# A change to a kernel

A Trainium2 kernel in Tile for eight cores. Each change is traced through the code before it is run; then its result is given, and at the end why.

## The inputs

From the reference program:

~~~python
kernel_name = 'mk_xattn_seq_d1_seqx_r4_088bf2'
~~~

The reference program's inputs, by name, type and shape, before any split over the cores:

~~~text
x: bfloat16 [8, 112, 320]
ctx_2048: bfloat16 [8, 375, 512]
fside_S_0: bfloat16 [112]
L0_xattn_W_q: bfloat16 [320, 320]
L0_xattn_W_k: bfloat16 [512, 320]
L0_xattn_W_v: bfloat16 [512, 320]
L0_xattn_W_k_ip: bfloat16 [512, 320]
L0_xattn_W_v_ip: bfloat16 [512, 320]
L0_xattn_W_out: bfloat16 [320, 320]
L0_xattn_b_out: bfloat16 [320]
~~~

## The kernel

This version passes the check below.

~~~python
import numpy as np
import ml_dtypes
from concourse import mybir
BF = mybir.dt.bfloat16
F32 = mybir.dt.float32
ACT = mybir.ActivationFunctionType
ALU = mybir.AluOpType
AX = mybir.AxisListType
B, S, C, T, E = 8, 112, 320, 375, 512
H, DH, NT = 20, 16, 4
TX = T - NT
CCH = [(0, 128), (128, 128), (256, 64)]
TCH = [(0, 128), (128, 128), (256, 115)]
TROW = [128, 128, 119]
CORES = ("core_a", "core_b", "hbm")
def input_shard_spec():
    return {"x": (CORES, None, None), "ctx_2048": (CORES, None, None)}
def _consts():
    m = np.zeros((128, 128 + 2 + 8 + 20), np.float32)
    m[:, :128] = np.eye(128)
    p = np.arange(128)
    m[:, 128] = 0.25 * ((p // 16) % 2 == 0)
    m[:, 129] = 0.25 * ((p // 16) % 2 == 1)
    m[p, 130 + p // 16] = 1.0
    return m
def kernel(tc, ins, outs):
    nc = tc.nc
    x, ctx, fs = ins["x"], ins["ctx_2048"], ins["fside_S_0"]
    wq, wk, wv = ins["L0_xattn_W_q"], ins["L0_xattn_W_k"], ins["L0_xattn_W_v"]
    wki, wvi, wo, bo = (ins["L0_xattn_W_k_ip"], ins["L0_xattn_W_v_ip"],
                        ins["L0_xattn_W_out"], ins["L0_xattn_b_out"])
    out = outs[0]
    cst_d = nc.inline_tensor(_consts().astype(ml_dtypes.bfloat16), name="cst")
    with tc.sbuf_pool(name="sb", bufs=1) as sb, tc.psum_pool(name="ps", bufs=1) as ps:
        def st(shape, dt, name):
            return sb.tile(shape, dt, name=name)
        def pt(tag, shape, dt=F32):
            return ps.tile(shape, dt, tag=tag, name=tag)
        cst = st([128, 158], BF, "cst_s")
        ident = cst[:, 0:128]
        cx = st([128, 3, E], BF, "cx")
        xs = st([S, C], BF, "xs")
        wqs = st([128, 3, C], BF, "wqs")
        wos = st([128, 3, C], BF, "wos")
        wks = st([128, 4, C], BF, "wks")
        wvs = st([128, 4, C], BF, "wvs")
        wkis = st([128, 4, C], BF, "wkis")
        wvis = st([128, 4, C], BF, "wvis")
        fss = st([S, 1], BF, "fss")
        bos = st([S, C], BF, "bos")
        for i in range(3):
            n = TROW[i]
            nc.sync.dma_start(out=cx[0:n, i, :], in_=ctx[0, i * 128:i * 128 + n, :])
        nc.scalar.dma_start(out=cst[:], in_=cst_d[:, :])
        nc.scalar.dma_start(out=xs[:], in_=x[0])
        r4 = lambda w: w[:, :].rearrange("(c p) f -> p c f", p=128)
        nc.sync.dma_start(out=wks[:], in_=r4(wk))
        nc.scalar.dma_start(out=wqs[:, 0:2, :], in_=wq[0:256, :].rearrange("(c p) f -> p c f", p=128))
        nc.scalar.dma_start(out=wqs[0:64, 2, :], in_=wq[256:320, :])
        nc.sync.dma_start(out=wvs[:], in_=r4(wv))
        nc.scalar.dma_start(out=wkis[:], in_=r4(wki))
        nc.sync.dma_start(out=wvis[:], in_=r4(wvi))
        nc.scalar.dma_start(out=wos[:, 0:2, :], in_=wo[0:256, :].rearrange("(c p) f -> p c f", p=128))
        nc.scalar.dma_start(out=wos[0:64, 2, :], in_=wo[256:320, :])
        nc.sync.dma_start(out=fss[:], in_=fs[:].unsqueeze(1))
        nc.sync.dma_start(out=bos[:], in_=bo[:].unsqueeze(0).broadcast_to([S, C]))
        textT = st([128, 4, T], BF, "textT")
        xT = st([128, 3, S], BF, "xT")
        for c in range(4):
            p = pt(f"S{c % 3}", [128, T], BF)
            for i in range(3):
                n = TROW[i]
                nc.tensor.transpose(p[:, i * 128:i * 128 + n], cx[0:n, i, c * 128:(c + 1) * 128], ident[0:n, 0:n])
            (nc.vector.tensor_copy if c % 2 else nc.scalar.copy)(textT[:, c, :], p[:])
        p = pt("A0", [128, 3, S], BF)
        for j, (o, n) in enumerate(CCH):
            nc.tensor.transpose(p[0:n, j, :], xs[:, o:o + n], ident[0:S, 0:S])
        nc.vector.tensor_copy(xT[:, 0:2, :], p[:, 0:2, :])
        nc.vector.tensor_copy(xT[0:64, 2, :], p[0:64, 2, :])
        qT = st([128, 3, S], BF, "qT")
        qB = st([128, 3, 4 * S], BF, "qB")
        kT = st([128, 3, TX], BF, "kT")
        nc.gpsimd.memset(qB[:], 0.0)
        for j, (o, n) in enumerate(CCH):
            p = pt("A1", [128, S])
            for k, (ko, kn) in enumerate(CCH):
                nc.tensor.matmul(p[0:n, :], lhsT=wqs[0:kn, k, o:o + n], rhs=xT[0:kn, k, :], start=k == 0, stop=k == 2)
            nc.scalar.copy(qT[0:n, j, :], p[0:n, :])
            for a in range(0, n, 32):
                pr = (a // 32) % 2
                for eo in range(2):
                    hs = (2 * pr + eo) * S
                    nc.vector.tensor_scalar(qB[a:a + 32, j, hs:hs + S], p[a:a + 32, :],
                                            cst[a:a + 32, 128 + eo:129 + eo], None, ALU.mult)
        for j, (o, n) in enumerate(CCH):
            p = pt(f"Y{j}", [128, TX])
            for c in range(4):
                nc.tensor.matmul(p[0:n, :], lhsT=wks[:, c, o:o + n], rhs=textT[:, c, 0:TX], start=c == 0, stop=c == 3)
            nc.scalar.copy(kT[0:n, j, :], p[0:n, :])
        G = st([128, 3, TX], BF, "G")
        VA = st([128, 3, H, DH + 1 + NT], BF, "VA")
        nc.gpsimd.memset(VA[:, :, :, DH:DH + 1], 1.0)
        n2p = pt("A0", [128, NT])
        ipsq = st([128, 4, NT], BF, "ipsq")
        ones = st([128, 128], BF, "ones")
        nc.gpsimd.memset(ones[:], 1.0)
        ipn = st([128, NT], F32, "ipn")
        nc.vector.tensor_tensor(ipsq[:], textT[:, :, TX:T], textT[:, :, TX:T], ALU.mult)
        for c in range(4):
            nc.tensor.matmul(n2p[:], lhsT=ones[:], rhs=ipsq[:, c, :], start=c == 0, stop=c == 3)
        nc.vector.tensor_scalar(ipn[:], n2p[:], 1e-24, None, ALU.max)
        cm = st([128, 80], F32, "cm")
        nc.gpsimd.memset(cm[:], -0.5)
        ipr = st([128, NT], F32, "ipr")
        nc.gpsimd.tensor_tensor(ipr[:], ipn[:], cm[:, 0:NT], ALU.pow)
        for i in range(3):
            o, n = TCH[i]
            p = pt(f"S{i}", [128, T - o])
            for c in range(4):
                nc.tensor.matmul(p[0:n, :], lhsT=textT[:, c, o:o + n], rhs=textT[:, c, o:T], start=c == 0, stop=c == 3)
            nc.vector.tensor_copy(G[0:n, i, o:o + n], p[0:n, 0:n])
            if i < 2:
                nc.scalar.mul(G[0:n, i, o + n:TX], p[0:n, n:TX - o], 2.0)
            nc.vector.scalar_tensor_tensor(
                VA[0:n, i, :, DH + 1:], p[0:n, TX - o:].unsqueeze(1).broadcast_to([n, H, NT]), 0.5,
                ipr[0:n, :].unsqueeze(1).broadcast_to([n, H, NT]), ALU.mult, ALU.mult)
        for i in range(3):
            o, n = TCH[i]
            p = pt(f"Y{i}", [128, C])
            for c in range(4):
                nc.tensor.matmul(p[0:n, :], lhsT=textT[:, c, o:o + n], rhs=wvs[:, c, :], start=c == 0, stop=c == 3)
            nc.vector.tensor_copy(VA[0:n, i, :, 0:DH], p[0:n, :].rearrange("p (h d) -> p h d", h=H))
        kB = st([128, 3, 32], BF, "kB")
        vB = st([128, 3, 80], BF, "vB")
        nc.gpsimd.memset(vB[:], 0.0)
        ipa = st([S, H, NT], F32, "ipa")
        vw = st([80, C], BF, "vw")
        for w, dst in ((wkis, 0), (wvis, 1)):
            p = pt("A0", [128, 3, NT])
            for j, (o, n) in enumerate(CCH):
                for c in range(4):
                    nc.tensor.matmul(p[0:n, j, :], lhsT=w[:, c, o:o + n], rhs=textT[:, c, TX:T], start=c == 0, stop=c == 3)
            for j, (o, n) in enumerate(CCH):
                nh = n // DH
                if dst == 0:
                    d = kB[0:n, j, 0:nh * NT]
                else:
                    d = vB[0:n, j, 32 * j:32 * j + nh * NT]
                nc.vector.tensor_tensor(
                    d.rearrange("p (h m) -> p h m", m=NT),
                    p[0:n, j, :].unsqueeze(1).broadcast_to([n, nh, NT]),
                    cst[0:n, 130:130 + nh].unsqueeze(2).broadcast_to([n, nh, NT]), ALU.mult)
        p = pt("A0", [S, 80])
        for j, (o, n) in enumerate(CCH):
            w = n // DH * NT
            nc.tensor.matmul(p[:, 32 * j:32 * j + w], lhsT=qT[0:n, j, :], rhs=kB[0:n, j, 0:w], start=True, stop=True)
        nc.vector.tensor_scalar(ipa[:].rearrange("p h m -> p (h m)"), p[:], 0.25, None, ALU.mult)
        p = pt("A1", [80, C])
        for j, (o, n) in enumerate(CCH):
            nc.tensor.matmul(p[:], lhsT=vB[0:n, j, :], rhs=wos[0:n, j, :], start=j == 0, stop=j == 2)
        nc.scalar.copy(vw[:], p[:])
        xb = st([S, C], F32, "xb")
        nc.gpsimd.tensor_tensor(xb[:], xs[:], bos[:], ALU.add)
        txt = st([S, H, DH], BF, "txt")
        pip = st([S, H, NT], BF, "pip")
        W4 = 4 * S
        def small(h0, nh, a, a0):
            def t(name, shape):
                return st(shape, F32, f"{name}{h0}")
            rD = t("rD", [S, nh, 1])
            nc.vector.reciprocal(rD[:], a[0:S, a0:a0 + nh, DH:DH + 1])
            nc.vector.tensor_tensor(txt[:, h0:h0 + nh, :], a[0:S, a0:a0 + nh, 0:DH],
                                    rD[:].broadcast_to([S, nh, DH]), ALU.mult)
            n1 = t("n1", [S, nh, 1])
            nc.vector.tensor_tensor(n1[:], a[0:S, a0:a0 + nh, 21:22], rD[:], ALU.mult)
            nc.vector.tensor_tensor(n1[:], n1[:], rD[:], ALU.mult)
            nc.vector.tensor_scalar(n1[:], n1[:], 1e-24, None, ALU.max)
            n2 = t("n2", [S, nh, 1])
            nc.gpsimd.tensor_tensor(n2[:], n1[:], cm[0:S, 0:nh].unsqueeze(2), ALU.pow)
            sm = t("sm", [S, nh, NT])
            nc.vector.tensor_tensor(n2[:], n2[:], rD[:], ALU.mult)
            nc.vector.tensor_tensor(sm[:], a[0:S, a0:a0 + nh, 17:21], n2[:].broadcast_to([S, nh, NT]), ALU.mult)
            nc.vector.tensor_tensor(sm[:], sm[:], ipa[:, h0:h0 + nh, :], ALU.add)
            mx = t("mx", [S, nh])
            nc.vector.tensor_reduce(mx[:], sm[:], AX.X, ALU.max)
            nc.vector.tensor_tensor(sm[:], sm[:], mx[:].unsqueeze(2).broadcast_to([S, nh, NT]), ALU.subtract)
            nc.scalar.activation(sm[:], sm[:], ACT.Exp)
            dn = t("dn", [S, nh])
            nc.vector.tensor_reduce(dn[:], sm[:], AX.X, ALU.add)
            nc.vector.reciprocal(dn[:], dn[:])
            nc.vector.tensor_scalar(dn[:], dn[:], fsf[:, 0:1], None, ALU.mult)
            nc.vector.tensor_tensor(pip[:, h0:h0 + nh, :], sm[:], dn[:].unsqueeze(2).broadcast_to([S, nh, NT]), ALU.mult)
        fsf = st([S, 1], F32, "fsf")
        nc.vector.tensor_copy(fsf[:], fss[:])
        eall = st([128, 5, 3, W4 + 16], BF, "eall")
        pall = st([128, 5, 3, W4 + 16], BF, "pall")
        nc.gpsimd.memset(eall[:, :, :, W4:], 0.0)
        nc.gpsimd.memset(pall[:, :, :, W4:], 0.0)
        for q in range(5):
            j, base = q // 2, 64 * (q % 2)
            es, pss = [], []
            for i in range(3):
                o, n = TCH[i]
                p = pt(f"S{i}", [128, W4])
                nc.tensor.matmul(p[0:n, :], lhsT=kT[base:base + 64, j, o:o + n], rhs=qB[base:base + 64, j, :], start=True, stop=True)
                e = eall[:, q, i, :]
                nc.scalar.activation(e[0:n, 0:W4], p[0:n, :], ACT.Exp)
                es.append(e)
            for jj in range(3):
                oj, nj = TCH[jj]
                p = pt(f"Y{jj}", [128, W4])
                for i in range(jj + 1):
                    n = TCH[i][1]
                    nc.tensor.matmul(p[0:nj, :], lhsT=G[0:n, i, oj:oj + nj], rhs=es[i][0:n, 0:W4], start=i == 0, stop=i == jj)
                pp = pall[:, q, jj, :]
                nc.vector.tensor_tensor(pp[0:nj, 0:W4], es[jj][0:nj, 0:W4], p[0:nj, :], ALU.mult)
                pss.append(pp)
            a = pt(f"A{q % 2}", [128, 4, 22])
            for h in range(4):
                for i in range(3):
                    n = TCH[i][1]
                    nc.tensor.matmul(a[:, h, 0:21], lhsT=es[i][0:n, h * S:h * S + 128], rhs=VA[0:n, i, 4 * q + h, :], start=i == 0, stop=i == 2)
            for h in range(4):
                for i in range(3):
                    n = TCH[i][1]
                    nc.tensor.matmul(a[:, h, 21:22], lhsT=pss[i][0:n, h * S:h * S + 128], rhs=ones[0:n, 0:1], start=i == 0, stop=i == 2)
            small(4 * q, 4, a, 0)
        txtT = st([128, 3, S], BF, "txtT")
        pipT = st([80, S], BF, "pipT")
        p = pt("S0", [128, 4, S], BF)
        tf = txt[:].rearrange("p h d -> p (h d)")
        for j, (o, n) in enumerate(CCH):
            nc.tensor.transpose(p[0:n, j, :], tf[:, o:o + n], ident[0:S, 0:S])
        nc.vector.tensor_copy(txtT[:, 0:2, :], p[:, 0:2, :])
        nc.vector.tensor_copy(txtT[0:64, 2, :], p[0:64, 2, :])
        p2 = pt("S1", [80, S], BF)
        nc.tensor.transpose(p2[:], pip[:].rearrange("p h m -> p (h m)"), ident[0:S, 0:S])
        nc.scalar.copy(pipT[:], p2[:])
        po = pt("S2", [S, C])
        for j, (o, n) in enumerate(CCH):
            nc.tensor.matmul(po[:], lhsT=txtT[0:n, j, :], rhs=wos[0:n, j, :], start=j == 0, stop=False)
        nc.tensor.matmul(po[:], lhsT=pipT[:], rhs=vw[:], start=False, stop=True)
        mine = st([S, C], BF, "mine")
        nc.vector.tensor_tensor(mine[:], po[:], xb[:], ALU.add)
        every = st([S, 8, C], BF, "every")
        with tc.collective(replica_groups=[list(range(8))], shared_outs=[every[:]], sems=1) as cc:
            (recv,) = cc.sems
            cc.remote_dma_broadcast_einops(every[:], mine[:], remote_sem=recv, repeat="R p f -> S p R f")
            cc.wait_inc(recv, 16, acquire=[every[:]])
        nc.sync.dma_start(out=out.rearrange("b s c -> s b c"), in_=every[:])
~~~

## The check

Each version is built for the chip and then run in the instruction-level simulator with its race detector on. The run must end, and the outputs must be finite and agree with the reference within bounds. A version can fail by a data race, a semaphore race, a deadlock, NaN or inf, wrong values, a read of memory that it has not written, or a refusal by the build. The simulator fills memory that was never written with NaN and refuses most reads of bytes that still belong to an earlier tile. Tile gives a tile its slot at its first write; tiles of one tag take their slots in the order in which the code first writes them, while other ready work may be reordered; a deadlock over slots is found when the kernel is built.

## Change 1, to the kernel above

~~~diff
--- before.py
+++ after.py
@@ -6,17 +6,24 @@
 ACT = mybir.ActivationFunctionType
 ALU = mybir.AluOpType
 AX = mybir.AxisListType
-B, S, C, T, E = 8, 112, 320, 375, 512
+ET = mybir.EngineType
+S, C, T, E = 112, 320, 375, 512
 H, DH, NT = 20, 16, 4
 TX = T - NT
-CCH = [(0, 128), (128, 128), (256, 64)]
+TP = 384
 TCH = [(0, 128), (128, 128), (256, 115)]
 TROW = [128, 128, 119]
+COFF = [0, 128, 192]
 CORES = ("core_a", "core_b", "hbm")
+BANK = 2048
+W4 = 4 * S
+QP = W4 + 16
+OP = 8 * S + 16
+LNS = float(2.0 ** 24)
 def input_shard_spec():
     return {"x": (CORES, None, None), "ctx_2048": (CORES, None, None)}
 def _consts():
-    m = np.zeros((128, 128 + 2 + 8 + 20), np.float32)
+    m = np.zeros((128, 140), np.float32)
     m[:, :128] = np.eye(128)
     p = np.arange(128)
     m[:, 128] = 0.25 * ((p // 16) % 2 == 0)
@@ -31,12 +38,15 @@
                         ins["L0_xattn_W_out"], ins["L0_xattn_b_out"])
     out = outs[0]
     cst_d = nc.inline_tensor(_consts().astype(ml_dtypes.bfloat16), name="cst")
+    V, A, P, M = nc.vector, nc.scalar, nc.gpsimd, nc.tensor
     with tc.sbuf_pool(name="sb", bufs=1) as sb, tc.psum_pool(name="ps", bufs=1) as ps:
         def st(shape, dt, name):
             return sb.tile(shape, dt, name=name)
-        def pt(tag, shape, dt=F32):
-            return ps.tile(shape, dt, tag=tag, name=tag)
-        cst = st([128, 158], BF, "cst_s")
+        cnt = [0]
+        def pt(bank, shape, dt=F32):
+            cnt[0] += 1
+            return ps.tile(shape, dt, name=f"ps{cnt[0]}", tag=f"ps{cnt[0]}", offset=bank * BANK)
+        cst = st([128, 140], BF, "cst_s")
         ident = cst[:, 0:128]
         cx = st([128, 3, E], BF, "cx")
         xs = st([S, C], BF, "xs")
@@ -48,200 +58,247 @@
         wvis = st([128, 4, C], BF, "wvis")
         fss = st([S, 1], BF, "fss")
         bos = st([S, C], BF, "bos")
+        warm = st([128, 512], BF, "warm")
+        tiny = st([128, 1], F32, "tiny")
+        textT = st([128, 4, TP], BF, "textT")
+        xT = st([128, 3, S], BF, "xT")
+        qT = st([128, 3, S], BF, "qT")
+        qB = st([128, 3, 2, S], BF, "qB")
+        kT = st([128, 3, TP], BF, "kT")
+        G = st([128, 3, TX], BF, "G")
+        VA = st([128, 3, H, DH + 1 + NT], BF, "VA")
+        ones = st([128, 128], BF, "ones")
+        eall = st([128, 3, 3, OP], BF, "eall")
+        pall = st([128, 5, 3, QP], BF, "pall")
+        kB = st([128, 3, 32], BF, "kB")
+        vB = st([128, 3, 80], BF, "vB")
+        r4 = lambda w: w[:, :].rearrange("(c p) f -> p c f", p=128)
+        nc.scalar.dma_start(out=cst[:], in_=cst_d[:, :])
         for i in range(3):
             n = TROW[i]
             nc.sync.dma_start(out=cx[0:n, i, :], in_=ctx[0, i * 128:i * 128 + n, :])
-        nc.scalar.dma_start(out=cst[:], in_=cst_d[:, :])
-        nc.scalar.dma_start(out=xs[:], in_=x[0])
-        r4 = lambda w: w[:, :].rearrange("(c p) f -> p c f", p=128)
-        nc.sync.dma_start(out=wks[:], in_=r4(wk))
-        nc.scalar.dma_start(out=wqs[:, 0:2, :], in_=wq[0:256, :].rearrange("(c p) f -> p c f", p=128))
-        nc.scalar.dma_start(out=wqs[0:64, 2, :], in_=wq[256:320, :])
+        nc.scalar.dma_start(out=wks[:], in_=r4(wk))
+        nc.sync.dma_start(out=xs[:], in_=x[0])
+        nc.sync.dma_start(out=wqs[:, 0:2, :], in_=wq[0:256, :].rearrange("(c p) f -> p c f", p=128))
+        nc.sync.dma_start(out=wqs[64:128, 2, :], in_=wq[256:320, :])
         nc.sync.dma_start(out=wvs[:], in_=r4(wv))
-        nc.scalar.dma_start(out=wkis[:], in_=r4(wki))
+        nc.sync.dma_start(out=wkis[:], in_=r4(wki))
         nc.sync.dma_start(out=wvis[:], in_=r4(wvi))
-        nc.scalar.dma_start(out=wos[:, 0:2, :], in_=wo[0:256, :].rearrange("(c p) f -> p c f", p=128))
-        nc.scalar.dma_start(out=wos[0:64, 2, :], in_=wo[256:320, :])
+        nc.sync.dma_start(out=wos[:, 0:2, :], in_=wo[0:256, :].rearrange("(c p) f -> p c f", p=128))
+        nc.sync.dma_start(out=wos[64:128, 2, :], in_=wo[256:320, :])
         nc.sync.dma_start(out=fss[:], in_=fs[:].unsqueeze(1))
         nc.sync.dma_start(out=bos[:], in_=bo[:].unsqueeze(0).broadcast_to([S, C]))
-        textT = st([128, 4, T], BF, "textT")
-        xT = st([128, 3, S], BF, "xT")
-        for c in range(4):
-            p = pt(f"S{c % 3}", [128, T], BF)
+        V.memset(warm[:], 0.0)
+        V.memset(tiny[:], 1.0)
+        P.memset(wqs[0:64, 2, :], 0.0)
+        P.memset(textT[:, :, T:TP], 0.0)
+        P.memset(ones[:], 1.0)
+        P.memset(vB[:], 0.0)
+        P.memset(VA[:, :, :, DH:DH + 1], 1.0)
+        P.memset(eall[:, 0:2, :, 8 * S:], 0.0)
+        P.memset(eall[:, 2, :, W4:W4 + 16], 0.0)
+        P.memset(pall[:, :, :, W4:], 0.0)
+        P.memset(wos[0:64, 2, :], 0.0)
+        with tc.manual_schedule(engines={ET.PE, ET.Activation, ET.DVE}):
+            A.activation(tiny[:], tiny[:], ACT.Ln)
+            A.activation(tiny[:], tiny[:], ACT.Exp)
+            wp = pt(7, [128, 512])
+            for _ in range(6):
+                M.matmul(wp[:], lhsT=warm[:, 0:128], rhs=warm[:], start=True, stop=True)
             for i in range(3):
                 n = TROW[i]
-                nc.tensor.transpose(p[:, i * 128:i * 128 + n], cx[0:n, i, c * 128:(c + 1) * 128], ident[0:n, 0:n])
-            (nc.vector.tensor_copy if c % 2 else nc.scalar.copy)(textT[:, c, :], p[:])
-        p = pt("A0", [128, 3, S], BF)
-        for j, (o, n) in enumerate(CCH):
-            nc.tensor.transpose(p[0:n, j, :], xs[:, o:o + n], ident[0:S, 0:S])
-        nc.vector.tensor_copy(xT[:, 0:2, :], p[:, 0:2, :])
-        nc.vector.tensor_copy(xT[0:64, 2, :], p[0:64, 2, :])
-        qT = st([128, 3, S], BF, "qT")
-        qB = st([128, 3, 4 * S], BF, "qB")
-        kT = st([128, 3, TX], BF, "kT")
-        nc.gpsimd.memset(qB[:], 0.0)
-        for j, (o, n) in enumerate(CCH):
-            p = pt("A1", [128, S])
-            for k, (ko, kn) in enumerate(CCH):
-                nc.tensor.matmul(p[0:n, :], lhsT=wqs[0:kn, k, o:o + n], rhs=xT[0:kn, k, :], start=k == 0, stop=k == 2)
-            nc.scalar.copy(qT[0:n, j, :], p[0:n, :])
-            for a in range(0, n, 32):
-                pr = (a // 32) % 2
-                for eo in range(2):
-                    hs = (2 * pr + eo) * S
-                    nc.vector.tensor_scalar(qB[a:a + 32, j, hs:hs + S], p[a:a + 32, :],
-                                            cst[a:a + 32, 128 + eo:129 + eo], None, ALU.mult)
-        for j, (o, n) in enumerate(CCH):
-            p = pt(f"Y{j}", [128, TX])
-            for c in range(4):
-                nc.tensor.matmul(p[0:n, :], lhsT=wks[:, c, o:o + n], rhs=textT[:, c, 0:TX], start=c == 0, stop=c == 3)
-            nc.scalar.copy(kT[0:n, j, :], p[0:n, :])
-        G = st([128, 3, TX], BF, "G")
-        VA = st([128, 3, H, DH + 1 + NT], BF, "VA")
-        nc.gpsimd.memset(VA[:, :, :, DH:DH + 1], 1.0)
-        n2p = pt("A0", [128, NT])
-        ipsq = st([128, 4, NT], BF, "ipsq")
-        ones = st([128, 128], BF, "ones")
-        nc.gpsimd.memset(ones[:], 1.0)
-        ipn = st([128, NT], F32, "ipn")
-        nc.vector.tensor_tensor(ipsq[:], textT[:, :, TX:T], textT[:, :, TX:T], ALU.mult)
-        for c in range(4):
-            nc.tensor.matmul(n2p[:], lhsT=ones[:], rhs=ipsq[:, c, :], start=c == 0, stop=c == 3)
-        nc.vector.tensor_scalar(ipn[:], n2p[:], 1e-24, None, ALU.max)
-        cm = st([128, 80], F32, "cm")
-        nc.gpsimd.memset(cm[:], -0.5)
-        ipr = st([128, NT], F32, "ipr")
-        nc.gpsimd.tensor_tensor(ipr[:], ipn[:], cm[:, 0:NT], ALU.pow)
-        for i in range(3):
-            o, n = TCH[i]
-            p = pt(f"S{i}", [128, T - o])
-            for c in range(4):
-                nc.tensor.matmul(p[0:n, :], lhsT=textT[:, c, o:o + n], rhs=textT[:, c, o:T], start=c == 0, stop=c == 3)
-            nc.vector.tensor_copy(G[0:n, i, o:o + n], p[0:n, 0:n])
-            if i < 2:
-                nc.scalar.mul(G[0:n, i, o + n:TX], p[0:n, n:TX - o], 2.0)
-            nc.vector.scalar_tensor_tensor(
-                VA[0:n, i, :, DH + 1:], p[0:n, TX - o:].unsqueeze(1).broadcast_to([n, H, NT]), 0.5,
-                ipr[0:n, :].unsqueeze(1).broadcast_to([n, H, NT]), ALU.mult, ALU.mult)
-        for i in range(3):
-            o, n = TCH[i]
-            p = pt(f"Y{i}", [128, C])
-            for c in range(4):
-                nc.tensor.matmul(p[0:n, :], lhsT=textT[:, c, o:o + n], rhs=wvs[:, c, :], start=c == 0, stop=c == 3)
-            nc.vector.tensor_copy(VA[0:n, i, :, 0:DH], p[0:n, :].rearrange("p (h d) -> p h d", h=H))
-        kB = st([128, 3, 32], BF, "kB")
-        vB = st([128, 3, 80], BF, "vB")
-        nc.gpsimd.memset(vB[:], 0.0)
-        ipa = st([S, H, NT], F32, "ipa")
-        vw = st([80, C], BF, "vw")
-        for w, dst in ((wkis, 0), (wvis, 1)):
-            p = pt("A0", [128, 3, NT])
-            for j, (o, n) in enumerate(CCH):
+                p = pt(i, [128, 4, 128], BF)
                 for c in range(4):
-                    nc.tensor.matmul(p[0:n, j, :], lhsT=w[:, c, o:o + n], rhs=textT[:, c, TX:T], start=c == 0, stop=c == 3)
-            for j, (o, n) in enumerate(CCH):
-                nh = n // DH
-                if dst == 0:
-                    d = kB[0:n, j, 0:nh * NT]
-                else:
-                    d = vB[0:n, j, 32 * j:32 * j + nh * NT]
-                nc.vector.tensor_tensor(
-                    d.rearrange("p (h m) -> p h m", m=NT),
-                    p[0:n, j, :].unsqueeze(1).broadcast_to([n, nh, NT]),
-                    cst[0:n, 130:130 + nh].unsqueeze(2).broadcast_to([n, nh, NT]), ALU.mult)
-        p = pt("A0", [S, 80])
-        for j, (o, n) in enumerate(CCH):
-            w = n // DH * NT
-            nc.tensor.matmul(p[:, 32 * j:32 * j + w], lhsT=qT[0:n, j, :], rhs=kB[0:n, j, 0:w], start=True, stop=True)
-        nc.vector.tensor_scalar(ipa[:].rearrange("p h m -> p (h m)"), p[:], 0.25, None, ALU.mult)
-        p = pt("A1", [80, C])
-        for j, (o, n) in enumerate(CCH):
-            nc.tensor.matmul(p[:], lhsT=vB[0:n, j, :], rhs=wos[0:n, j, :], start=j == 0, stop=j == 2)
-        nc.scalar.copy(vw[:], p[:])
-        xb = st([S, C], F32, "xb")
-        nc.gpsimd.tensor_tensor(xb[:], xs[:], bos[:], ALU.add)
-        txt = st([S, H, DH], BF, "txt")
-        pip = st([S, H, NT], BF, "pip")
-        W4 = 4 * S
-        def small(h0, nh, a, a0):
-            def t(name, shape):
-                return st(shape, F32, f"{name}{h0}")
-            rD = t("rD", [S, nh, 1])
-            nc.vector.reciprocal(rD[:], a[0:S, a0:a0 + nh, DH:DH + 1])
-            nc.vector.tensor_tensor(txt[:, h0:h0 + nh, :], a[0:S, a0:a0 + nh, 0:DH],
-                                    rD[:].broadcast_to([S, nh, DH]), ALU.mult)
-            n1 = t("n1", [S, nh, 1])
-            nc.vector.tensor_tensor(n1[:], a[0:S, a0:a0 + nh, 21:22], rD[:], ALU.mult)
-            nc.vector.tensor_tensor(n1[:], n1[:], rD[:], ALU.mult)
-            nc.vector.tensor_scalar(n1[:], n1[:], 1e-24, None, ALU.max)
-            n2 = t("n2", [S, nh, 1])
-            nc.gpsimd.tensor_tensor(n2[:], n1[:], cm[0:S, 0:nh].unsqueeze(2), ALU.pow)
-            sm = t("sm", [S, nh, NT])
-            nc.vector.tensor_tensor(n2[:], n2[:], rD[:], ALU.mult)
-            nc.vector.tensor_tensor(sm[:], a[0:S, a0:a0 + nh, 17:21], n2[:].broadcast_to([S, nh, NT]), ALU.mult)
-            nc.vector.tensor_tensor(sm[:], sm[:], ipa[:, h0:h0 + nh, :], ALU.add)
-            mx = t("mx", [S, nh])
-            nc.vector.tensor_reduce(mx[:], sm[:], AX.X, ALU.max)
-            nc.vector.tensor_tensor(sm[:], sm[:], mx[:].unsqueeze(2).broadcast_to([S, nh, NT]), ALU.subtract)
-            nc.scalar.activation(sm[:], sm[:], ACT.Exp)
-            dn = t("dn", [S, nh])
-            nc.vector.tensor_reduce(dn[:], sm[:], AX.X, ALU.add)
-            nc.vector.reciprocal(dn[:], dn[:])
-            nc.vector.tensor_scalar(dn[:], dn[:], fsf[:, 0:1], None, ALU.mult)
-            nc.vector.tensor_tensor(pip[:, h0:h0 + nh, :], sm[:], dn[:].unsqueeze(2).broadcast_to([S, nh, NT]), ALU.mult)
-        fsf = st([S, 1], F32, "fsf")
-        nc.vector.tensor_copy(fsf[:], fss[:])
-        eall = st([128, 5, 3, W4 + 16], BF, "eall")
-        pall = st([128, 5, 3, W4 + 16], BF, "pall")
-        nc.gpsimd.memset(eall[:, :, :, W4:], 0.0)
-        nc.gpsimd.memset(pall[:, :, :, W4:], 0.0)
-        for q in range(5):
-            j, base = q // 2, 64 * (q % 2)
-            es, pss = [], []
+                    M.transpose(p[:, c, 0:n], cx[0:n, i, c * 128:(c + 1) * 128], ident[0:n, 0:n])
+                (A.copy if i == 1 else V.tensor_copy)(textT[:, :, i * 128:i * 128 + n], p[:, :, 0:n])
+            n2p = pt(3, [128, NT])
+            ipsq = st([128, 4, NT], BF, "ipsq")
+            V.tensor_tensor(ipsq[:], textT[:, :, TX:T], textT[:, :, TX:T], ALU.mult)
+            gps = []
             for i in range(3):
                 o, n = TCH[i]
-                p = pt(f"S{i}", [128, W4])
-                nc.tensor.matmul(p[0:n, :], lhsT=kT[base:base + 64, j, o:o + n], rhs=qB[base:base + 64, j, :], start=True, stop=True)
-                e = eall[:, q, i, :]
-                nc.scalar.activation(e[0:n, 0:W4], p[0:n, :], ACT.Exp)
-                es.append(e)
-            for jj in range(3):
-                oj, nj = TCH[jj]
-                p = pt(f"Y{jj}", [128, W4])
-                for i in range(jj + 1):
-                    n = TCH[i][1]
-                    nc.tensor.matmul(p[0:nj, :], lhsT=G[0:n, i, oj:oj + nj], rhs=es[i][0:n, 0:W4], start=i == 0, stop=i == jj)
-                pp = pall[:, q, jj, :]
-                nc.vector.tensor_tensor(pp[0:nj, 0:W4], es[jj][0:nj, 0:W4], p[0:nj, :], ALU.mult)
-                pss.append(pp)
-            a = pt(f"A{q % 2}", [128, 4, 22])
-            for h in range(4):
-                for i in range(3):
-                    n = TCH[i][1]
-                    nc.tensor.matmul(a[:, h, 0:21], lhsT=es[i][0:n, h * S:h * S + 128], rhs=VA[0:n, i, 4 * q + h, :], start=i == 0, stop=i == 2)
-            for h in range(4):
-                for i in range(3):
-                    n = TCH[i][1]
-                    nc.tensor.matmul(a[:, h, 21:22], lhsT=pss[i][0:n, h * S:h * S + 128], rhs=ones[0:n, 0:1], start=i == 0, stop=i == 2)
-            small(4 * q, 4, a, 0)
-        txtT = st([128, 3, S], BF, "txtT")
-        pipT = st([80, S], BF, "pipT")
-        p = pt("S0", [128, 4, S], BF)
-        tf = txt[:].rearrange("p h d -> p (h d)")
-        for j, (o, n) in enumerate(CCH):
-            nc.tensor.transpose(p[0:n, j, :], tf[:, o:o + n], ident[0:S, 0:S])
-        nc.vector.tensor_copy(txtT[:, 0:2, :], p[:, 0:2, :])
-        nc.vector.tensor_copy(txtT[0:64, 2, :], p[0:64, 2, :])
-        p2 = pt("S1", [80, S], BF)
-        nc.tensor.transpose(p2[:], pip[:].rearrange("p h m -> p (h m)"), ident[0:S, 0:S])
-        nc.scalar.copy(pipT[:], p2[:])
-        po = pt("S2", [S, C])
-        for j, (o, n) in enumerate(CCH):
-            nc.tensor.matmul(po[:], lhsT=txtT[0:n, j, :], rhs=wos[0:n, j, :], start=j == 0, stop=False)
-        nc.tensor.matmul(po[:], lhsT=pipT[:], rhs=vw[:], start=False, stop=True)
-        mine = st([S, C], BF, "mine")
-        nc.vector.tensor_tensor(mine[:], po[:], xb[:], ALU.add)
+                p = pt(4 + i, [128, T - o])
+                gps.append(p)
+                for c in range(4):
+                    M.matmul(p[0:n, :], lhsT=textT[:, c, o:o + n], rhs=textT[:, c, o:T], start=c == 0, stop=c == 3)
+                V.tensor_copy(G[0:n, i, o:o + n], p[0:n, 0:n])
+                if i < 2:
+                    A.mul(G[0:n, i, o + n:TX], p[0:n, n:TX - o], 2.0)
+                if i == 0:
+                    for c in range(4):
+                        M.matmul(n2p[:], lhsT=ones[:], rhs=ipsq[:, c, :], start=c == 0, stop=c == 3)
+                    ipn = st([128, NT], F32, "ipn")
+                    V.tensor_scalar(ipn[:], n2p[:], 1e-24, None, ALU.max)
+                    ipl = st([128, NT], F32, "ipl")
+                    A.activation(ipl[:], ipn[:], ACT.Ln, scale=LNS)
+                    ipr = st([128, NT], F32, "ipr")
+                    A.activation(ipr[:], ipl[:], ACT.Exp, scale=-0.5)
+                V.scalar_tensor_tensor(
+                    VA[0:n, i, :, DH + 1:], p[0:n, TX - o:].unsqueeze(1).broadcast_to([n, H, NT]), 2048.0,
+                    ipr[0:n, :].unsqueeze(1).broadcast_to([n, H, NT]), ALU.mult, ALU.mult)
+            def kt(j):
+                p = pt(4 + j, [128, TP])
+                for c in range(4):
+                    M.matmul(p[:], lhsT=wks[:, c, COFF[j]:COFF[j] + 128], rhs=textT[:, c, :], start=c == 0, stop=c == 3)
+                (A.copy if j != 1 else V.tensor_copy)(kT[:, j, :], p[:])
+            kt(0)
+            p = pt(0, [128, 3, S], BF)
+            for j in range(3):
+                M.transpose(p[:, j, :], xs[:, COFF[j]:COFF[j] + 128], ident[0:S, 0:S])
+            V.tensor_copy(xT[:], p[:])
+            kt(1)
+            qp = pt(7, [128, 3, S])
+            for j in range(3):
+                for k in range(3):
+                    M.matmul(qp[:, j, :], lhsT=wqs[:, k, COFF[j]:COFF[j] + 128], rhs=xT[:, k, :], start=k == 0, stop=k == 2)
+            for eo in range(2):
+                V.tensor_scalar(qB[:, :, eo, :], qp[:], cst[:, 128 + eo:129 + eo], None, ALU.mult)
+            A.copy(qT[:], qp[:])
+            def rnd(o, i):
+                r0 = 2 if o == 2 else 0
+                p = pt(0, [128, 4, 512])
+                for r in range(r0, 4):
+                    M.matmul(p[:, r, 0:2 * S], lhsT=kT[32 * r:32 * r + 32, o, i * 128:i * 128 + 128],
+                             rhs=qB[32 * r:32 * r + 32, o, :, :].rearrange("p e s -> p (e s)"), start=True, stop=True)
+                nr = 4 - r0
+                n = TCH[i][1]
+                A.activation(eall[0:n, o, i, 0:nr * 2 * S].rearrange("p (r f) -> p r f", r=nr), p[0:n, r0:4, 0:2 * S], ACT.Exp)
+            def vproj(i):
+                o, n = TCH[i]
+                p = pt(4 + i, [128, C])
+                for c in range(4):
+                    M.matmul(p[0:n, :], lhsT=textT[:, c, o:o + n], rhs=wvs[:, c, :], start=c == 0, stop=c == 3)
+                V.tensor_copy(VA[0:n, i, :, 0:DH], p[0:n, :].rearrange("p (h d) -> p h d", h=H))
+            def eT(q, i, lo, n):
+                b = (q % 2) * W4
+                return eall[0:n, q // 2, i, b + lo:b + lo + (W4 if lo == 0 else 128)]
+            def yy(q):
+                for jj in range(3):
+                    oj, nj = TCH[jj]
+                    p = pt(4 + jj, [128, W4])
+                    for i in range(jj + 1):
+                        n = TCH[i][1]
+                        M.matmul(p[0:nj, :], lhsT=G[0:n, i, oj:oj + nj], rhs=eT(q, i, 0, n), start=i == 0, stop=i == jj)
+                    V.tensor_tensor(pall[0:nj, q, jj, 0:W4], eT(q, jj, 0, nj), p[0:nj, :], ALU.mult)
+            def av(q, a, a0):
+                for h in range(4):
+                    b = (q % 2) * W4 + h * S
+                    for i in range(3):
+                        n = TCH[i][1]
+                        M.matmul(a[:, a0 + h, 0:21], lhsT=eall[0:n, q // 2, i, b:b + 128], rhs=VA[0:n, i, 4 * q + h, :], start=i == 0, stop=i == 2)
+            def nn(q, a, a0):
+                for h in range(4):
+                    for i in range(3):
+                        n = TCH[i][1]
+                        M.matmul(a[:, a0 + h, 21:22], lhsT=pall[0:n, q, i, h * S:h * S + 128], rhs=ones[0:n, 0:1], start=i == 0, stop=i == 2)
+            rnd(0, 0)
+            kt(2)
+            rnd(0, 1)
+            vproj(0)
+            rnd(0, 2)
+            vproj(1)
+            vproj(2)
+            yy(0)
+            a1 = pt(7, [128, 16, 22])
+            rnd(1, 0)
+            av(0, a1, 0)
+            yy(1)
+            rnd(1, 1)
+            av(1, a1, 4)
+            nn(0, a1, 0)
+            ipa = st([S, H, NT], F32, "ipa")
+            vw = st([80, C], BF, "vw")
+            for w, isk in ((wkis, True), (wvis, False)):
+                p = pt(4, [128, 3, NT])
+                for j in range(3):
+                    for c in range(4):
+                        M.matmul(p[:, j, :], lhsT=w[:, c, COFF[j]:COFF[j] + 128], rhs=textT[:, c, TX:T], start=c == 0, stop=c == 3)
+                for j in range(3):
+                    if isk:
+                        lo, nh, d = 0, 8, kB[:, j, :]
+                    else:
+                        lo, nh = (64, 4) if j == 2 else (0, 8)
+                        d = vB[lo:128, j, 32 * j:32 * j + nh * NT]
+                    h0 = 130 + (lo // 16)
+                    V.tensor_tensor(
+                        d.rearrange("p (h m) -> p h m", m=NT),
+                        p[lo:128, j, :].unsqueeze(1).broadcast_to([128 - lo, nh, NT]),
+                        cst[lo:128, h0:h0 + nh].unsqueeze(2).broadcast_to([128 - lo, nh, NT]), ALU.mult)
+            p = pt(5, [S, 3, 32])
+            for j in range(3):
+                M.matmul(p[:, j, :], lhsT=qT[:, j, :], rhs=kB[:, j, :], start=True, stop=True)
+            V.tensor_scalar(ipa[:, 0:16, :].rearrange("p h m -> p (h m)"), p[:, 0:2, :].rearrange("p j f -> p (j f)"), 0.25, None, ALU.mult)
+            V.tensor_scalar(ipa[:, 16:20, :].rearrange("p h m -> p (h m)"), p[:, 2, 16:32], 0.25, None, ALU.mult)
+            p = pt(6, [80, C])
+            for j in range(3):
+                M.matmul(p[:], lhsT=vB[:, j, :], rhs=wos[:, j, :], start=j == 0, stop=j == 2)
+            A.copy(vw[:], p[:])
+            rnd(1, 2)
+            nn(1, a1, 4)
+            yy(2)
+            rnd(2, 0)
+            av(2, a1, 8)
+            yy(3)
+            rnd(2, 1)
+            av(3, a1, 12)
+            nn(2, a1, 8)
+            rnd(2, 2)
+            yy(4)
+            nn(3, a1, 12)
+            a2 = pt(0, [128, 4, 22])
+            av(4, a2, 0)
+            nn(4, a2, 0)
+            xb = st([S, C], F32, "xb")
+            P.tensor_tensor(xb[:], xs[:], bos[:], ALU.add)
+            txt = st([S, H, DH], BF, "txt")
+            pip = st([S, H, NT], BF, "pip")
+            fsf = st([S, 1], F32, "fsf")
+            V.tensor_copy(fsf[:], fss[:])
+            def small(h0, nh, a):
+                def t(name, shape):
+                    return st(shape, F32, f"{name}{h0}")
+                bc = lambda v: v[:].unsqueeze(2).broadcast_to([S, nh, NT])
+                rD = t("rD", [S, nh])
+                V.reciprocal(rD[:], a[0:S, :, DH])
+                n1 = t("n1", [S, nh])
+                V.tensor_tensor(n1[:], a[0:S, :, 21], rD[:], ALU.mult)
+                V.tensor_tensor(n1[:], n1[:], rD[:], ALU.mult)
+                V.tensor_scalar(n1[:], n1[:], 1e-24, None, ALU.max)
+                n2 = t("n2", [S, nh])
+                A.activation(n2[:], n1[:], ACT.Ln, scale=LNS)
+                A.activation(n2[:], n2[:], ACT.Exp, scale=-0.5)
+                V.tensor_tensor(txt[:, h0:h0 + nh, :], a[0:S, :, 0:DH],
+                                rD[:].unsqueeze(2).broadcast_to([S, nh, DH]), ALU.mult)
+                V.scalar_tensor_tensor(n2[:], n2[:], 4096.0, rD[:], ALU.mult, ALU.mult)
+                sm = t("sm", [S, nh, NT])
+                V.tensor_tensor(sm[:], a[0:S, :, 17:21], bc(n2), ALU.mult)
+                V.tensor_tensor(sm[:], sm[:], ipa[:, h0:h0 + nh, :], ALU.add)
+                mx = t("mx", [S, nh])
+                V.tensor_reduce(mx[:], sm[:], AX.X, ALU.max)
+                V.tensor_tensor(sm[:], sm[:], bc(mx), ALU.subtract)
+                A.activation(sm[:], sm[:], ACT.Exp)
+                dn = t("dn", [S, nh])
+                V.tensor_reduce(dn[:], sm[:], AX.X, ALU.add)
+                V.reciprocal(dn[:], dn[:])
+                V.scalar_tensor_tensor(pip[:, h0:h0 + nh, :], sm[:], fsf[:, 0:1], bc(dn), ALU.mult, ALU.mult)
+            small(0, 16, a1)
+            small(16, 4, a2)
+            txtT = st([128, 3, S], BF, "txtT")
+            pipT = st([80, S], BF, "pipT")
+            p = pt(1, [128, 3, S], BF)
+            tf = txt[:].rearrange("p h d -> p (h d)")
+            for j in range(3):
+                M.transpose(p[:, j, :], tf[:, COFF[j]:COFF[j] + 128], ident[0:S, 0:S])
+            V.tensor_copy(txtT[:], p[:])
+            p2 = pt(2, [80, S], BF)
+            M.transpose(p2[:], pip[:].rearrange("p h m -> p (h m)"), ident[0:S, 0:S])
+            V.tensor_copy(pipT[:], p2[:])
+            po = pt(3, [S, C])
+            for j in range(3):
+                M.matmul(po[:], lhsT=txtT[:, j, :], rhs=wos[:, j, :], start=j == 0, stop=False)
+            M.matmul(po[:], lhsT=pipT[:], rhs=vw[:], start=False, stop=True)
+            mine = st([S, C], BF, "mine")
+            V.tensor_tensor(mine[:], po[:], xb[:], ALU.add)
         every = st([S, 8, C], BF, "every")
         with tc.collective(replica_groups=[list(range(8))], shared_outs=[every[:]], sems=1) as cc:
             (recv,) = cc.sems
~~~

### Trace

1. Hunks in diff order.
   - Constants: adds `TP=384`, `COFF=[0,128,192]`, `BANK`, `W4`, `QP=464`, `OP=912`, `LNS=2^24`. Drops `CCH` and `B`. Narrows the constant matrix to 140 columns.
   - `pt`: now gives a unique tag per call with `offset=bank * BANK`.
   - SBUF tiles: gathered at the top. `textT` and `kT` widen to 384, `qB` becomes [128,3,2,S], `eall` becomes [128,3,3,OP].
   - Loads: the third chunk of `wqs` and `wos` moves to partitions 64:128. Memsets cover the lower halves and the pads.
   - Body: PE, Activation and DVE come under `tc.manual_schedule`. Scores use K=32 row groups over banks 0-3, and pow becomes Ln/Exp.
   - Tail: the output projection uses overlapping chunks; the collective is unchanged.

2. Names. Is a removed name still used? `CCH`, `B` and `cm` appear nowhere in the new body or the unchanged tail. `P` is the engine and `p` the PSUM tile, and `T` stays 375. `m[p, 130 + p // 16]` reaches column 137 of 140, and the highest read is `cst[64:128, 134:138]`. The `small` names (`n10`, `n20`, `n116`, `n216`) do not collide.

3. Overlapping chunks: does the contraction count channels 192..255 twice? Chunk 1 is 128..255 and chunk 2 is 192..319. For `qp`, k=2 reads `wqs[:, 2, ...]`: rows 0:64 come from `P.memset(wqs[0:64, 2, :], 0.0)`, and rows 64:128 from `wq[256:320]`. `xT[:, 2, :]` has channels 256..319 on partitions 64..127. The duplicate meets zero and is finite, so it adds nothing. The same holds for `wos` in `vw` and `po`, whose lower half is memset too. `vB[0:64, 2, :]` also stays zero, because the j=2 write starts at `lo=64`.

4. Heads. Row group r of chunk o covers partitions 32r..32r+31, two heads, and `qB[:, :, eo, :]` keeps one of them scaled by 0.25. For o=0, r=3, eo=1 that is head 7, at `eall` column 784. `av(1)` with h=3 reads 448+336=784 to 912, exactly `OP`; columns 896..911 are memset. For o=2, r runs 2..3, which is channels 256..319, heads 16..19, at columns 0..447. `av(4)` with h=3 reads 336..463, and 448..463 are memset. A middle case, q=2 h=3, reads 336..463, where the surplus 16 columns are head 12 and finite. Each surplus column only feeds output partitions 112..127, which `small` skips with `0:S`.

5. Pads. `kt` reads `textT[:, c, :]` through column 383. Transposes give 0..374, and `P.memset(textT[:, :, T:TP], 0.0)` gives 375..383. All of `kT` is written before `rnd(o,2)` reads 256..383. The last transpose has an odd count, 119; the Trainium skill's PSUM page says the half-word after the last element is zeroed. That is column 119 of a 128-wide slot, and only `p[:, :, 0:n]` is copied. The next slot starts aligned.

6. PSUM sizes. `rnd` takes [128,4,512] fp32, 8192 bytes: banks 0-3, with r in bank r. `kt` uses 1536 bytes, the G tile 1500, `a1` 16*22*4=1408, `qp` 1344, `wp` 2048. Each matmul output stays in one bank.

7. Does K=32 at partition 96 hold? `kT[32 * r:32 * r + 32, ...]` and `qB[32 * r:...]` start together at 0/32/64/96. The Trainium skill's TensorE page lists 96 among row tile positions. Its PSUM page warns that different row tiles must not write one bank together. Here r writes `p[:, r, 0:2 * S]`, a different bank each, so that warning is met. The activation reads `p[0:n, r0:4, 0:224]` across banks, and for o=2 only banks 2 and 3, which were written.

8. Could fixed offsets deadlock or overwrite a live tile? Walk each bank in program order.
   - Bank 7: `wp` (six matmuls, no reader), then `qp` (last readers `V.tensor_scalar` and `A.copy(qT)`), then `a1`, written first by `av(0)` after those.
   - Banks 4-6: each G tile is read by the copy, mul and `scalar_tensor_tensor` before `kt(0)`, `kt(1)`, `kt(2)`. Then `vproj`, `yy`, the IP tiles on 4, 5 and 6, then `yy(2)` onward. The second IP tile on bank 4 starts after the `kB` writes read the first.
   - Banks 0-3: transposes 0..2, `n2p` on 3, the x transpose on 0, nine `rnd` tiles each consumed by its Exp, then `a2` on 0, `txtT` on 1, `pipT` on 2, `po` on 3.
   Every reuse follows the last reader in the printed order. With three engines held to that order, each wait points backwards, so no cycle forms. The slot mechanism behind `offset=` is not printed; the lines give it no forward dependency to trip on.

9. Data order. `rnd(0,0..2)` and all `vproj` precede `yy(0)`/`av(0)`. `rnd(1,2)` precedes `yy(2)`. `rnd(2,2)` precedes `yy(4)`. `nn(0)` follows `yy(0)`, and `nn(3)` follows `yy(3)`. `small(0,16,a1)` follows `nn(3)`. `pall` reads stop at 464=`QP`, pad memset. `fsf` and `ipa` are written before `small`.

10. Written bits in `a1`. Groups of three matmuls per h open and close one after another, even with `av` and `nn` alternating over q. Does `start` of `nn(0)` spoil `av(1)`? It clears bits, not data, and no later matmul accumulates into `a1[:, 4:8, 0:21]`. Closed. `qp`, n2p and IP groups are likewise sequential.

11. Norms. `ipr` = exp(-0.5 ln(n·2^24)) = n^-0.5/4096, and 2048 makes it 0.5·n^-0.5, the old 0.5 factor. In `small`, 4096 restores n^-0.5. At the floor 1e-24 the Ln input is about 1.7e-17, positive and normal, so no NaN. `tiny` is memset to 1 before its Ln.

12. G and IP values. G columns 0:371, 128:371 and 256:371 are filled, and `yy` reads only i<=jj. `p[:, 2, 16:32]` selects heads 16..19 of chunk 2, since its first four heads are 12..15. `ipa[:, 16:20]` receives them. `vB[64:128, 2, 64:80]` matches pip columns 64..79. All `kB` columns are written with nh=8.

13. Engine legality. GpSimd touches only SBUF (memsets, `xb`). Vector instructions have at most one PSUM input: in `small`, `a` pairs with `rD` or `n2` from SBUF. V and A both read `qp` and the G tile, but within one tile Tile serializes same-bank pairs. PSUM is written by PE alone. `reciprocal` on `a[0:S, :, DH]` is a strided [112,nh] read. SBUF growth is small.

14. Weighing. No fault was met. The riskiest new access is the four-bank `rnd` tile with row groups at 0..96: `p[:, r, 0:2 * S]` keeps row tiles in separate banks, and each Exp precedes the next tile in the printed order. Residual risk lies in builder rules for `offset=`, `manual_schedule` and base partition 96. The forecast is a pass.

Verdict before the run: it passes the check (chance of passing: 71 in 100).

### Result

The version passed the check.

## Why change 1 passed

A near version read memory that it had not written, or went out of bounds:

~~~text
concourse.bass_interp.WorkerFailure: Worker process crashed during simulation: 1 (exit code 1), 2 (exit code 1), 3 (exit code 1), 4 (exit code 1), 5 (exit code 1), 6 (exit code 1), 7 (exit code 1), 8 (exit code 1)
Worker 1 raised RuntimeError: Attempt to read data for sbuf tensor eall_121 (id: 27) accessed memory that's partially uninitialized
(The other workers' errors are in this exception's `raised`, and on stderr.)
~~~

From that version to this one:

~~~diff
--- before.py
+++ after.py
@@ -96,5 +96,6 @@
         P.memset(vB[:], 0.0)
         P.memset(VA[:, :, :, DH:DH + 1], 1.0)
-        P.memset(eall[:, :, :, 8 * S:], 0.0)
+        P.memset(eall[:, 0:2, :, 8 * S:], 0.0)
+        P.memset(eall[:, 2, :, W4:W4 + 16], 0.0)
         P.memset(pall[:, :, :, W4:], 0.0)
         P.memset(wos[0:64, 2, :], 0.0)
~~~

The near version broke at the pad of `eall`, whose last chunk is shorter than the others. For o=2, `r0 = 2`, so the Exp in `rnd` writes only `nr * 2 * S` = 448 columns of slot 2, where slots 0 and 1 get 896. `av(4)` with h=3 starts at b=336 and reads 128 columns as the stationary operand, 336..463. Columns 448..463 of slot 2 have one writer, `P.memset(eall[:, 2, :, W4:W4 + 16], 0.0)`. For slots 0 and 1 the furthest read is 784..911, and `P.memset(eall[:, 0:2, :, 8 * S:], 0.0)` fills 896..911.

The near version zeroed columns 896..911 of all three slots, so 448..463 of slot 2 had no writer. Its message, a read of `eall_121` that is "partially uninitialized", is that of `av(4)` at h=3, the only read in the code that reaches columns 448..463 of slot 2: of its 128 columns 112 were written and 16 were not. The two versions differ only in these memsets, and nothing reads columns 896..911 of slot 2, which the repair leaves unwritten. The `yy(4)` reads stop at column 447.

The rule comes from the message and the check: every byte a matmul's operand reads must have been written, even where its result lands in output partitions 112..127 that `small` skips with `0:S`.

The trace in hindsight. Step 4 decided it: it counts the read 336..463 and names the memset of 448..463. It gives no false number.

Step 14 ranks the four-bank `rnd` tile as riskiest; the near run failed instead at the pad that step 4 had closed.

Step 9's "`pall` reads stop at 464=`QP`" recounts: 3*112+128 = 464. Step 13's "SBUF growth is small" was not summed. Step 8 is wrong in one detail: it says that each G tile is read by the mul, but `if i < 2` gives the third tile no `A.mul`; its other readers still precede `kt(2)`, so the bank order stands.

Step 8 rested on the unprinted behaviour of `offset=` and `manual_schedule`. The result settles that the build and simulator accepted these, and the row groups starting at partition 96, in this kernel; no run on a chip is shown.

To carry over. When chunks of one buffer are filled to different widths and a fixed 128-column operand reads past the data, compute the last column read for each chunk and find the write that covers it, at that chunk's own offset.
